# A change to a kernel

A Trainium2 kernel in raw Bass. Each change is traced through the code before it is run; then its result is given, and at the end why.

## The inputs

The reference program's inputs, by name, type and shape:

~~~text
L0_attn_hidden_states: float32 [8, 256, 128]
L0_attn_in_proj_w: float32 [512, 128]
L0_attn_conv_w: float32 [256, 32, 4]
L0_attn_conv_b: float32 [256]
L0_attn_ln_g: float32 [256]
L0_attn_ln_b: float32 [256]
L0_attn_fc_w: float32 [128, 256]
L0_attn_fc_b: float32 [128]
L0_attn_cproj_w: float32 [256, 128]
L0_attn_cproj_b: float32 [256]
L0_attn_out_w: float32 [128, 256]
L0_ffn_gate_w: float32 [8, 128]
L0_ffn_w1: float32 [8, 128, 352]
L0_ffn_w2: float32 [8, 352, 128]
L0_ffn_w3: float32 [8, 128, 352]
L1_attn_Wqkv: float32 [128, 384]
L1_attn_bqkv: float32 [384]
L1_attn_Wout: float32 [128, 128]
L1_attn_bout: float32 [128]
L1_attn_omega: float32 [8, 32]
L1_ffn_w1_w: float32 [512, 128]
L1_ffn_w1_s: float32 [512]
L1_ffn_w2_w: float32 [512, 128]
L1_ffn_w2_s: float32 [512]
L1_ffn_h1_w: float32 [512, 512]
L1_ffn_h1_s: float32 [512]
L1_ffn_h2_w: float32 [512, 512]
L1_ffn_h2_s: float32 [512]
L1_ffn_w3_w: float32 [128, 512]
L1_ffn_w3_s: float32 [128]
~~~

## The kernel

This version passes the check below. Parts that the changes do not touch are left out, as marked.

~~~python
import numpy as np
import concourse.bass as bass
from concourse import mybir
from contextlib import ExitStack
P = 128
BATCHES, SEQ, D = 8, 256, 128
TOKENS = BATCHES * SEQ
TILES = SEQ // P
INNER, TAPS, GROUPS = 256, 4, 8
PAD = TAPS - 1
GROUP_WIDTH = INNER // GROUPS
EXPERTS, TOP_K, HIDDEN = 8, 2, 352
HIDDEN_TILES = -(-HIDDEN // P)
SLOT_TILES = TOKENS * TOP_K // P + EXPERTS - 1
DUMMY_TILES = EXPERTS - 1
FULL_AFTER = ((4, 9), (6, 6))
AHEAD = sum(n for _, n in FULL_AFTER)
PHASE_ENDS = [b for b, _ in FULL_AFTER] + [TOKENS // 256]
PHASE_TILES = [n for _, n in FULL_AFTER] + [SLOT_TILES - AHEAD]
PHASE_FIRST = [sum(PHASE_TILES[:k]) for k in range(len(PHASE_TILES))]
PHASES = len(PHASE_TILES)
STEP_K = TILES * TOP_K
WIDE = D + 2
AT_SCORE, AT_DEST = D, D + 1
ANSWERS = TOKENS * TOP_K + (EXPERTS + DUMMY_TILES) * P
RING = 11
EARLY_BATCHES = 4
FIRST_TILES = TOKENS // BATCHES * EARLY_BATCHES * TOP_K // P + EXPERTS - 1 - FULL_AFTER[0][1]
FIRST_END = AHEAD + FIRST_TILES
REGION = TOKENS + P
ROWS = EXPERTS * REGION + DUMMY_TILES * P
HEADS, FEATS = 16, 32
HEAD_DIM = D // HEADS
GROUP_HEADS = P // FEATS
HEAD_GROUPS = HEADS // GROUP_HEADS
FF = 512
FF_TILES = FF // P
ATTENTION_STEPS, MLP_LAG = 12, 3
EARLY = 2
FLY = 3
EPS = 1e-5
ROUTE_BANK = (6, 6, 6, 6, 6, 6, 6, 7)
AT_RANK = SEQ + 32
AT_COUNT = AT_RANK + TILES * EXPERTS
TABLE_STEPS = 16
SPLIT_AT = (15, 17, 19, 21, 27, 29, 31, 33)
EXPERTS_AT = {0: (0, 1), 1: (2, 3), 2: (4, 5), 3: (6,), 4: (7,)}
LOW_FIRST = {2: 2, 3: 4, 4: 6, 5: 7}
LOW_LAST = {1: (0, 1), 2: (3,), 3: (5,)}
C_IDENT, C_BEFORE, C_KVMASK = 0, P, 2 * P
C_IOTA = C_KVMASK + 2 * FEATS
C_BASE = C_IOTA + EXPERTS
C_UPTO = C_BASE + EXPERTS
C_TILE = C_UPTO + EXPERTS * EXPERTS
C_ROW = C_TILE + SLOT_TILES
MEMSETS = 5
C_TINY = C_ROW + SLOT_TILES
C_DEST = C_TINY + 1
C_SPLIT = C_DEST + BATCHES * TILES * TOP_K
C_ALL = C_SPLIT + 3
def steps(engine, count, lag, step, ahead=0, first=0, left=0):
    for i in range(first, lag + 1):
        step(i)
    with engine.Fori(lag + 1, count - ahead) as i:
        step(i)
    for i in range(count - ahead, count + lag - left):
        step(i)
def attention(step, first=0, end=ATTENTION_STEPS):
    for s in range(first, end):
        step(s)
def alone(engine, carrier):
    engine.sem_inc(carrier, 1)
def live(n, count):
    return not isinstance(n, int) or 0 <= n < count
def wait(engine, semaphore, value):
    if not isinstance(value, int) or value > 0:
        engine.wait_ge(semaphore, value)
def build(nc, A, out):
# ... lines 79 to 82 left out
    with ctx:
# ... lines 84 to 119 left out
        before = sb("before", [P, P], bf16)
        ones_bf = sb("ones_bf", [P, P], bf16)
        ones = sb("ones", [P, FEATS])
        minus_half = sb("minus_half", [P, TILES])
        eps = sb("eps", [P, TILES])
# ... lines 125 to 141 left out
        touched = sb("touched", [P, 1])
# ... lines 143 to 223 left out
        x2T = work[:, 1, SEQ:]
        rden, att = work[:, 2, SEQ:], work[:, 3, 0:SEQ]
        x2_hi, x2_lo = ([w[:, n, 0:SEQ] for n in range(2)] for w in (xT_hi, xT_lo))
# ... lines 227 to 234 left out
        def g_rooms(b):
            return (x3T_hi[:, 0:FF_TILES, :], x3T_lo[:, 0:FF_TILES, :]) if isinstance(b, int) and b == BATCHES - 1 else (g_hi, g_lo)
# ... lines 237 to 244 left out
        ps = ctx.enter_context(nc.psum_tensor("ps", [P, 8, 512], fp32))
# ... lines 246 to 250 left out
        def qk_ps(b, part):
            return ps[:, 7 if isinstance(b, int) and b == 0 and part == 0 else 1, (1 - part) * SEQ:(2 - part) * SEQ]
        def first_bank(i, m):
            return opening_bank[m] if isinstance(i, int) and i == 0 else in_bank[m]
        def half_bank(bank, m):
            return ps[:, bank + m % 2, m // 2 * SEQ:(m // 2 + 1) * SEQ]
        def second_bank(b, m):
            return ps[:, 4 + (m + 2) % 4, 0:SEQ] if isinstance(b, int) and b == 0 else half_bank(4, m)
# ... lines 259 to 266 left out
        mo = sems("mo", "tr hi lo up act1 hid hid_tr hidT down out stored_ahead")
# ... lines 268 to 270 left out
        at = sems("at", "ones sum1 res mv rstd x2 tr x2T lo qk st v_mm v_tok"
# ... lines 272 to 279 left out
        def _(sp):
# ... lines 281 to 289 left out
            for half, sem in enumerate((ld["w13_a"], ld["w13_b"])):
                part = slice(half * EXPERTS // 2, (half + 1) * EXPERTS // 2)
                sp.dma_start(w13[:, part, :], A["w13"][:, part, :]).then_inc(sem, 16)
# ... lines 293 to 344 left out
            load_answers(0)
            load_rows(SLOT_TILES - 2, 1)
            load_answers(1)
            load_rows(SLOT_TILES - 1, 1)
            load_answers(2)
            load_answers(3)
            for j in range(FLY):
                sp.wait_ge(mo_out[j], 16 * ((SLOT_TILES - AHEAD) // FLY))
            for b in range(EARLY_BATCHES, BATCHES):
                load_answers(b)
            def store(b):
                sp.wait_ge(ff["out"], b + 1)
                sp.dma_start(out.rearrange("(b t p) d -> b p t d", t=TILES, p=P)[b],
                             f_out.rearrange("p (t d) -> p t d", d=D)).then_inc(ff["stored"], 16)
            steps(sp, BATCHES - 1, 0, store)
            for t in range(TILES):
                sp.wait_ge(ff["out"], BATCHES + t)
                sp.dma_start(out.rearrange("(b t p) d -> b t p d", t=TILES, p=P)[BATCHES - 1, t],
                             f_out[:, t * D:(t + 1) * D]).then_inc(ff["stored"], 16)
            sp.wait_ge(ff["stored"], 16 * (BATCHES + 1))
        @block.gpsimd
        def _(pool):
            pool.memset(ones[:, :], 1.0).then_inc(wt["memset"], 1)
            pool.memset(ones_bf[:, :], 1.0).then_inc(wt["memset"], 1)
            pool.memset(ones_all, 1.0).then_inc(wt["memset"], 1)
            pool.memset(minus_half[:, :], -0.5).then_inc(wt["memset"], 1)
            pool.memset(eps[:, :], EPS).then_inc(wt["memset"], 1)
            def inverse_root(sem_mv, sem, n, mv_, veps_, rstd_, tiles):
                pool.wait_ge(sem_mv, 2 * n)
                wait(pool, sem, 2 * n - 2)
                nc.gpsimd.tensor_tensor(veps_[:, 0:tiles], mv_[:, 0:tiles, 1], eps[:, 0:tiles], ALU.add).then_inc(sem, 1)
                pool.wait_ge(sem, 2 * n - 1)
                for t in range(0, tiles, TILES):
                    last = nc.gpsimd.tensor_tensor(rstd_[:, t:t + TILES], veps_[:, t:t + TILES], minus_half[:, :], ALU.pow)
                last.then_inc(sem, 1)
            pool.wait_ge(wt["memset"], MEMSETS)
            pool.wait_ge(ld["const"], 16)
            nc.gpsimd.tensor_copy(rows_of[:, :, :, AT_DEST].bitcast(u32),
                                  const[:, C_DEST:C_SPLIT].bitcast(u32).rearrange("p (b r) -> p b r", b=BATCHES)).then_inc(wt["memset"], 1)
            pool.wait_ge(wt["memset"], MEMSETS + 1)
            def scatter(b, some):
                phase = sum(b >= end for end in PHASE_ENDS)
                for r in some:
                    nc.gpsimd.indirect_dma_start(
                        routed[:, :], bass.IndirectOffsetOnAxis(ap=row[:, b, r:r + 1], axis=0),
                        rows_of[:, b, r, :], None).then_inc(sent_of[phase], 16)
            def norm_root(b):
                if live(b, BATCHES):
                    wait(pool, g0["pre"], b - 1)
                    inverse_root(g0["mv"], g0["rstd"], b + 1, mv_h, veps_h, rstd_hs[:, b % 2, :], TILES)
            def first_root(b):
                if live(b, BATCHES):
                    inverse_root(g0["mv1"], g0["rstd1"], b + 1, mv_of[b % 2], veps, rstd_of[b % 2], TILES)
            def scatter_some(b, some):
                if live(b, BATCHES):
                    pool.wait_ge(g0["kept"], b + 1)
                    pool.wait_ge(g0["score"], b + 1)
                    pool.wait_ge(g0["row"], b + 1)
                    alone(pool, carrier["pool"])
                    scatter(b, some)
            def route_step(i):
                norm_root(i - 1)
                scatter_some(i - 4, range(2, 4))
                first_root(i - 2)
                scatter_some(i - 3, range(0, 2))
# ... lines 410 to 421 left out
            def split_qk(i):
# ... lines 423 to 425 left out
                else:
                    pool.wait_ge(wt["att_hi"], 1)
                    nc.gpsimd.tensor_tensor(qk_lo[:, :, :], qk_w[:, :, :], qk_hi[:, :, :].bitcast(fp32), ALU.subtract).then_inc(wt["att_lo"], 1)
            def split_ff_in(i):
# ... lines 430 to 432 left out
                else:
                    pool.wait_ge(wt["fi_hi"], 1)
                    nc.gpsimd.tensor_tensor(fi_lo, ff_in, fi_hi.bitcast(fp32), ALU.subtract).then_inc(wt["fi_lo"], 1)
# ... lines 436 to 438 left out
            def split_bout(n):
# ... lines 440 to 446 left out
                elif n in (2, 5):
                    nc.gpsimd.tensor_tensor(rest, bout[:, :] if n == 2 else rest, part, ALU.subtract).then_inc(at["bout3"], 1)
# ... lines 449 to 470 left out
            def answers_sum(b):
                if live(b, BATCHES):
                    pool.wait_ge(at_got[b], 16)
                    wait(pool, at["res"], b)
                    nc.gpsimd.tensor_tensor(sum1[:, :, :], got(b)[:, :, 0, :], got(b)[:, :, 1, :], ALU.add).then_inc(at["sum1"], 1)
            def x2_residual(b):
                if live(b, BATCHES):
                    pool.wait_ge(at["sum1"], b + 1)
                    wait(pool, at["x2"], b - 1)
                    nc.gpsimd.tensor_tensor(res2_of[b % 2][:, :].rearrange("p (t d) -> p t d", d=D), sum1[:, :, :],
                                            x_kept[:, b, :, :], ALU.add).then_inc(at["res"], 1)
            def low_x2(b):
                if live(b, BATCHES):
                    pool.wait_ge(at["x2T"], b + 1)
                    wait(pool, at["qk"], 2 * b - 2)
                    nc.gpsimd.tensor_tensor(x2_lo[b % 2], x2T, x2_hi[b % 2].bitcast(fp32), ALU.subtract).then_inc(at["lo"], 1)
            def x2_root(b):
                if live(b, BATCHES):
                    inverse_root(at["mv"], at["rstd"], b + 1, mv_of[b % 2], veps, rstd_of[b % 2], TILES)
# ... lines 490 to 492 left out
            def attention_step(s):
                answers_sum(s)
                x3_root(s - 6)
                x2_root(s - 1)
                low_x2(s - 2)
                x2_residual(s)
            def mlp_first(i):
                pass
            def mlp_rest(i):
                b = i - 3
                if live(b, BATCHES - 1):
                    inverse_root(ff["mv"], ff["rstd"], b + 1, mv, veps, rstd, TILES)
                if live(i, BATCHES):
                    for m in range(FF_TILES // 2 if isinstance(i, int) and i in (1, BATCHES - 1) else FF_TILES):
                        pool.wait_ge(ff["a_hi"], FF_TILES * i + m + 1)
                        nc.gpsimd.tensor_tensor(a_lo[:, m, :], f_a[:, m, :], a_hi[:, m, :].bitcast(fp32), ALU.subtract).then_inc(ff["a_lo"], 1)
            for t in range(31):
                store_answers(t)
                if t >= AHEAD - 1:
                    prepare(t - AHEAD + 1)
            def attention_first():
                store_answers(31)
                answers_sum(0)
                x2_residual(0)
                store_answers(32)
                answers_sum(1)
                x2_residual(1)
                x2_root(0)
                store_answers(33)
                store_answers(34)
                x2_root(1)
                low_x2(0)
                store_answers(35)
                answers_sum(2)
                x2_residual(2)
                pool.wait_ge(wt["ff_lo"], 2 * FF_TILES)
                pool.memset(own_column, 0.0).then_inc(at["ones"], 1)
                pool.wait_ge(at["ones"], 1)
                for c in range(GROUP_HEADS):
                    last = pool.memset(own_column[:, c, c * HEAD_DIM:(c + 1) * HEAD_DIM], 1.0)
                last.then_inc(at["ones"], 1)
                store_answers(36)
                store_answers(37)
                low_x2(1)
                store_answers(38)
                x2_root(2)
                answers_sum(3)
                x2_residual(3)
                low_x2(2)
                x2_root(3)
                answers_sum(4)
                x2_residual(4)
            attention_first()
            attention(attention_step, first=5, end=ATTENTION_STEPS + 1)
            x3_root(7)
            mlp_rest(1)
            steps(pool, BATCHES, MLP_LAG, mlp_rest, ahead=1, first=EARLY)
        @block.scalar
        def _(act):
            act.dma_start(w_gate[:, :], A["w_gate"]).then_inc(ld["front"], 16)
            for tile, src in ((ln_gb, "ln_gb"), (fc_b, "fc_b"), (cproj_b, "cproj_b"), (gate_wT, "gate_wT")):
                act.dma_start(tile[:, :], A[src]).then_inc(ld["conv"], 16)
            act.wait_ge(wt["memset"], MEMSETS)
            nc.scalar.activation(touched[:, :], ones[:, 0:1], ACT.Silu)
            act.wait_ge(ld["front"], 16 * 3)
            nc.scalar.activation(front_hi[:, TAPS, :], w_gate[:, :], ACT.Copy).then_inc(wt["front_hi"], 1)
            def front_high(t):
                act.wait_ge(wt["conv_mm"], t + 1)
                nc.scalar.activation(front_hi[:, 0:TAPS, t * P:(t + 1) * P].rearrange("p k (g o) -> p k g o", o=GROUP_WIDTH),
                                     front_of(t), ACT.Copy).then_inc(wt["front_hi"], 1)
            def high_part(b):
                if b <= 1:
                    act.wait_ge(ld["x"] if b else ld["x_first"], 16)
                wait(act, g0["front"], b - 1)
                nc.scalar.activation(xT_hi[:, b % 2, :], xT_in[:, b, :], ACT.Copy).then_inc(g0["x_hi"], 1)
            def gate_of(b):
                act.wait_ge(g0["front"], b + 1)
                wait(act, g0["h"], b)
                nc.scalar.activation(gate[:, :, :], front_ps[b % 2][:, :, INNER:], ACT.Silu).then_inc(g0["gate"], 1)
            high_part(0)
# ... lines 573 to 586 left out
            def exps_of(b):
                if live(b, BATCHES):
                    act.wait_ge(g0["below"], b + 1)
                    wait(act, g0["score"], b)
                    nc.scalar.activation(exps[:, :, :], below[:, :, :], ACT.Exp).then_inc(g0["exps"], 1)
# ... lines 592 to 595 left out
            def conv_step(i):
# ... lines 597 to 600 left out
                if live(i - 3, BATCHES):
                    exps_of(i - 3)
                    nc.scalar.activation(touched[:, :], ones[:, 0:1], ACT.Silu)
# ... lines 604 to 658 left out
            def biased_and_squared(b, part):
                if live(b, BATCHES):
                    act.wait_ge(at["qk"], 2 * b + part + 1)
# ... lines 662 to 667 left out
            def key_exps(b):
                if live(b, BATCHES):
                    act.wait_ge(at["kf"], b + 1)
                    wait(act, at["kv_mm"], b)
                    nc.scalar.activation(kp[:, :, :, :].rearrange("p g t f -> p g (t f)"), features, ACT.Exp).then_inc(at["kp"], 1)
            def query_exps(b):
                if live(b, BATCHES):
                    act.wait_ge(at["qf"], b + 1)
                    wait(act, at["nd"], b)
                    nc.scalar.activation(qp[:, :, :], features, ACT.Exp).then_inc(at["qp"], 1)
            def turned_x2(b):
                if live(b, BATCHES):
                    act.wait_ge(at["tr"], b + 1)
                    wait(act, at["qk"], 2 * b - 2)
                    nc.scalar.activation(x2_hi[b % 2], ps[:, 0, 0:SEQ], ACT.Copy)
                    wait(act, at["v_mm"], b)
                    wait(act, at["lo"], b)
                    nc.scalar.activation(x2T, ps[:, 0, 0:SEQ], ACT.Copy).then_inc(at["x2T"], 1)
# ... lines 686 to 696 left out
            def mlp_first(i, tiles=range(FF_TILES)):
                if isinstance(i, int) and i == 0:
# ... lines 699 to 702 left out
                    act.wait_ge(at["lo"], BATCHES)
                    act.wait_ge(at["v_tok"], BATCHES)
                for m in tiles:
                    if live(i, BATCHES):
                        n = FF_TILES * i + m
                        act.wait_ge(ff["in_mm"], n + 1)
                        wait(act, ff["act"], n - FF_TILES + 1)
                        nc.scalar.activation(f_silu[:, m, :], ps[:, first_bank(i, m), 0:SEQ], ACT.Silu,
                                             scale=ff_s[:, 0, m:m + 1]).then_inc(ff["silu"], 1)
            def third_gelu(b, tiles):
                if live(b, BATCHES):
                    for m in tiles:
                        act.wait_ge(ff["h2_mm"], FF_TILES * b + m + 1)
                        wait(act, ff["out_mm"], b)
                        nc.scalar.activation(f_last[:, m, :], half_bank(6, m), ACT.Gelu,
                                             scale=ff_s[:, 3, m:m + 1]).then_inc(ff["g2"], 1)
            def second_gelu(b, tiles):
                if live(b, BATCHES):
                    for m in tiles:
                        n = FF_TILES * b + m
                        act.wait_ge(ff["h1_mm"], n + 1)
                        wait(act, ff["g_lo"], n - FF_TILES + 1)
                        nc.scalar.activation(f_g[:, m, :], second_bank(b, m), ACT.Gelu,
                                             scale=ff_s[:, 2, m:m + 1]).then_inc(ff["g1"], 1)
            def mlp_rest(i):
                for pair in range(0, FF_TILES, 2):
                    third_gelu(i - 2, (pair, pair + 1))
                    second_gelu(i - 1, (pair, pair + 1))
            def mlp_step(i):
                mlp_first(i)
                mlp_rest(i)
            expert_step(39)
            turned_x2(0)
            expert_step(40)
            biased_and_squared(0, 0)
            expert_step(41)
            turned_x2(1)
            expert_step(42)
            biased_and_squared(0, 1)
            key_exps(0)
            biased_and_squared(1, 0)
            query_exps(0)
            turned_x2(2)
            biased_and_squared(1, 1)
            key_exps(1)
            biased_and_squared(2, 0)
            attention(attention_step, first=4, end=ATTENTION_STEPS - 1)
            nc.scalar.activation(touched[:, :], ones[:, 0:1], ACT.Silu)
            mlp_first(0)
            mlp_first(1, (0, 1))
            high_x3(6)
            mlp_first(1, (2,))
            second_gelu(0, range(FF_TILES))
            mlp_first(1, (3,))
            mlp_first(2)
            third_gelu(0, (0, 1))
            second_gelu(1, (0, 1))
            high_x3(7)
            third_gelu(0, (2, 3))
            second_gelu(1, (2, 3))
            steps(act, BATCHES, MLP_LAG, mlp_step, first=MLP_LAG, left=3)
            third_gelu(6, (0, 1))
            second_gelu(7, (0, 1))
            second_gelu(7, (2, 3))
            third_gelu(6, (2, 3))
            third_gelu(7, range(FF_TILES))
            nc.scalar.activation(touched[:, :], ones[:, 0:1], ACT.Sqrt)
            for t in range(TILES):
                act.wait_ge(ff["mv"], 2 * (BATCHES + t))
                nc.scalar.activation(veps[:, t:t + 1], mv[:, t, 1:2], ACT.Sqrt, bias=eps[:, t:t + 1]).then_inc(ff["deviation"], 1)
        @block.vector
        def _(dve):
# ... lines 775 to 777 left out
            def split(hi, lo, src, sem_hi, sem_lo, n):
                V.tensor_copy(hi, src).then_inc(sem_hi, 1)
                dve.wait_ge(sem_hi, n)
                V.tensor_tensor(lo, src, hi.bitcast(fp32), ALU.subtract).then_inc(sem_lo, 1)
            def row_sums(src, stats_, tiles, width, sem):
                for t in range(tiles):
                    last = V.bn_stats(stats_[:, t, :], src[:, t * width:(t + 1) * width])
                last.then_inc(sem, 1)
            def row_moments(stats_, mv_, tiles, sem, n):
                dve.wait_ge(sem, 2 * n - 1)
                alone(dve, carrier["dve"])
                for t in range(tiles):
                    last = V.bn_aggr(mv_[:, t, :], stats_[:, t, :])
                last.then_inc(sem, 1)
            def moments(src, stats_, mv_, tiles, width, sem, n):
                row_sums(src, stats_, tiles, width, sem)
                row_moments(stats_, mv_, tiles, sem, n)
            def normalise(dst, src, mv_, rstd_, tiles, width, sem):
                for t in range(tiles):
                    cols = slice(t * width, (t + 1) * width)
                    last = V.tensor_scalar(dst[:, cols], src[:, cols], mv_[:, t, 0:1], rstd_[:, t:t + 1],
                                           ALU.subtract, ALU.mult)
                last.then_inc(sem, 1)
            def normalise_rows(b, src, mv_, rstd_, sem):
                for t in range(TILES):
                    last = V.scalar_tensor_tensor(x_kept[:, b, t, :], src[:, t * D:(t + 1) * D], mv_[:, t, 0:1],
                                                  rstd_[:, t:t + 1].to_broadcast([P, D]), ALU.subtract, ALU.mult)
                last.then_inc(sem, 1)
# ... lines 806 to 813 left out
            def low_part(b):
                dve.wait_ge(g0["x_hi"], b + 1)
                wait(dve, g0["front"], b - 1)
                V.tensor_tensor(xT_lo[:, b % 2, :], xT_in[:, b, :], xT_hi[:, b % 2, :].bitcast(fp32), ALU.subtract).then_inc(g0["x_lo"], 1)
            dve.wait_ge(wt["front_hi"], 1)
            V.tensor_tensor(front_lo[:, TAPS, :], w_gate[:, :], front_hi[:, TAPS, :].bitcast(fp32), ALU.subtract).then_inc(wt["front_lo"], 1)
            low_part(0)
            for t in range(2):
                dve.wait_ge(wt["front_hi"], t + 2)
                V.tensor_tensor(front_lo[:, 0:TAPS, t * P:(t + 1) * P].rearrange("p k (g o) -> p k g o", o=GROUP_WIDTH), front_of(t),
                                front_hi[:, 0:TAPS, t * P:(t + 1) * P].bitcast(fp32).rearrange("p k (g o) -> p k g o", o=GROUP_WIDTH),
                                ALU.subtract).then_inc(wt["front_lo"], 1)
# ... lines 826 to 830 left out
            V.tensor_copy(before[:, :], const[:, C_BEFORE:C_BEFORE + P]).then_inc(wt["before"], 1)
            V.tensor_scalar(base_row[:, :, :], const[:, C_BASE:C_BASE + EXPERTS].unsqueeze(1).to_broadcast([P, TILES, EXPERTS]),
                            ident[:, 0:1], None, ALU.mult).then_inc(wt["before"], 1)
            V.tensor_copy(first_rows[:, :], const[:, C_ROW:C_ROW + max(PHASE_TILES)]).then_inc(wt["before"], 1)
# ... lines 835 to 837 left out
            def split3(parts, src, whole, part, rest, sem):
                if src is not whole:
                    V.tensor_copy(whole, src).then_inc(wt["small"], 1)
                V.tensor_copy(parts, src).then_inc(sem, 1)
                if src is not whole:
                    dve.wait_ge(wt["small"], 3)
                dve.wait_ge(sem, 1)
                V.tensor_scalar(part, parts, less[0], None, ALU.mult).then_inc(sem, 1)
                dve.wait_ge(sem, 2)
                V.tensor_tensor(rest, whole, part, ALU.subtract).then_inc(sem, 1)
                dve.wait_ge(sem, 3)
                V.tensor_copy(parts, rest).then_inc(sem, 1)
                dve.wait_ge(sem, 4)
                V.tensor_scalar(part, parts, less[1], None, ALU.mult).then_inc(sem, 1)
                dve.wait_ge(sem, 5)
                V.tensor_tensor(rest, rest, part, ALU.subtract).then_inc(sem, 1)
                dve.wait_ge(sem, 6)
                V.tensor_scalar(parts, rest, less[2], None, ALU.mult).then_inc(sem, 1)
            whole_b = conv_b[:, :]
            split3(conv_b3[:, :], whole_b, whole_b, b_part, b_rest, wt["conv_b3"])
            def small_weights():
                dve.wait_ge(wt["small_mm"], 4)
                V.scalar_tensor_tensor(fc_g[:, :, :], ps[:, 2, 0:D].unsqueeze(1).to_broadcast([P, 2, D]), -1.0 / INNER, fc_g[:, :, :],
                                       ALU.mult, ALU.add).then_inc(wt["fc_g"], 1)
                V.tensor_copy(mid_out[:, :], ps[:, 4, 0:D]).then_inc(wt["small"], 1)
                V.tensor_tensor(fc_bias[:, :], ps[:, 6, 0:1], fc_b[:, :], ALU.add).then_inc(wt["small"], 1)
# ... lines 864 to 874 left out
            def best_at(b):
# ... lines 876 to 881 left out
                V.tensor_tensor(below[:, :, :], top[:, :, :], top[:, :, 0:1].to_broadcast([P, TILES, EXPERTS]),
                                ALU.subtract).then_inc(g0["below"], 1)
# ... lines 884 to 889 left out
            def mark_both(b):
                dve.wait_ge(g0["choice"], 4 * b + 3)
                wait(dve, g0["rank_mm"], b)
                V.tensor_tensor(either[:, :, :], by_choice[:, :, 0, :], by_choice[:, :, 1, :], ALU.add).then_inc(g0["choice"], 1)
            def add_first(b):
                dve.wait_ge(g0["choice"], 4 * b + 4)
                wait(dve, g0["carry"], b)
                V.tensor_tensor(earlier[:, 1, :], earlier[:, 0, :], either[:, 0, :], ALU.add).then_inc(g0["added"], 1)
            count_ps = [ps[:, n, AT_COUNT:AT_COUNT + EXPERTS] for n in ROUTE_BANK]
            def read_counts(b):
                phase = PHASE_ENDS.index(b + 1)
                if phase == 0:
                    dve.wait_ge(wt["before"], 10)
                    V.tensor_scalar(need_i[:, :], count_ps[b], float(P - 1), None, ALU.add).then_inc(tb["rest"], 1)
                else:
                    dve.wait_ge(tb["step"], TABLE_STEPS * phase)
                if b == BATCHES - 1:
                    V.tensor_tensor(ends[:, :], count_ps[b], base, ALU.add).then_inc(tb["ends"], 1)
                V.tensor_scalar(n_tiles_i[:, :], count_ps[b], float(P - 1) if b == BATCHES - 1 else 0.0, None, ALU.add).then_inc(tb["step"], 1)
            tri = const[:, C_UPTO:C_UPTO + EXPERTS * EXPERTS].rearrange("p (a b) -> p a b", b=EXPERTS)
            def share_tiles(phase):
# ... lines 911 to 914 left out
                V.tensor_tensor(avail[:, :], n_tiles[:, :], taken[:, 0:EXPERTS], ALU.subtract).then_inc(tb["step"], 1)
# ... lines 916 to 922 left out
                V.tensor_tensor(share[:, :], upto[:, 1:], upto[:, 0:EXPERTS], ALU.subtract).then_inc(tb["step"], 1)
            def list_tiles(phase):
# ... lines 925 to 929 left out
                V.scalar_tensor_tensor(skip_rows[:, :], share[:, :], -float(P), region_step[:, :], ALU.mult, ALU.add).then_inc(tb["step"], 1)
# ... lines 931 to 939 left out
                V.tensor_tensor(start_t[:, mine], start_f[:, 0:n], first_rows[:, 0:n], ALU.add).then_inc(tb["ready"], 1)
                V.tensor_tensor(taken[:, 0:EXPERTS], taken[:, 0:EXPERTS], share[:, :], ALU.add).then_inc(tb["step"], 1)
                dve.wait_ge(tb["step"], at + 6)
                V.tensor_tensor(region_step[:, :], taken[:, 1:EXPERTS + 1], taken[:, 0:EXPERTS], ALU.subtract).then_inc(tb["step"], 1)
                dve.wait_ge(tb["ready"], phase + 1)
                V.tensor_scalar(first_rows[:, :], const[:, C_TILE:C_TILE + max(PHASE_TILES)], taken[:, 0:1], float(P), ALU.add,
                                ALU.mult).then_inc(tb["step"], 1)
                dve.wait_ge(tb["step"], at + 7)
                V.tensor_scalar(region_step[:, :], region_step[:, :], float(P), float(REGION), ALU.mult, ALU.add).then_inc(tb["step"], 1)
            def first_shares():
# ... lines 950 to 953 left out
                V.tensor_tensor(first_share[:, :], need[:, :], taken[:, 0:EXPERTS], ALU.subtract).then_inc(tb["rest"], 1)
# ... lines 955 to 957 left out
                V.tensor_tensor(taken[:, EXPERTS:2 * EXPERTS], taken[:, 0:EXPERTS], first_share[:, :], ALU.add).then_inc(tb["rest"], 1)
            def first_steps():
                dve.wait_ge(tb["rest"], 5)
                V.tensor_tensor(upto_p[:, :, :], tri, first_share[:, :].unsqueeze(1).to_broadcast([P, EXPERTS, EXPERTS]), ALU.mult).then_inc(tb["rest"], 1)
                V.tensor_tensor(step_2[:, :], taken[:, 1:], taken[:, 0:2 * EXPERTS], ALU.subtract).then_inc(tb["rest"], 1)
# ... lines 963 to 965 left out
                V.tensor_tensor(step_2[:, 0:EXPERTS], step_2[:, 0:EXPERTS], first_share[:, :], ALU.subtract).then_inc(tb["rest"], 1)
                dve.wait_ge(tb["rest"], 9)
                V.scalar_tensor_tensor(step_2[:, :], step_2[:, :], float(P), region_2[:, :], ALU.mult, ALU.add).then_inc(tb["rest"], 1)
            def share_rest():
# ... lines 970 to 974 left out
                V.tensor_tensor(share[:, :], n_tiles[:, :], taken[:, EXPERTS:2 * EXPERTS], ALU.subtract).then_inc(tb["step"], 1)
                dve.wait_ge(tb["step"], at + 3)
                V.tensor_tensor(upto_p[:, :, :], tri, share[:, :].unsqueeze(1).to_broadcast([P, EXPERTS, EXPERTS]), ALU.mult).then_inc(tb["step"], 1)
                V.scalar_tensor_tensor(step_2[:, EXPERTS:], share[:, :], -float(P), step_2[:, EXPERTS:], ALU.mult, ALU.add).then_inc(tb["step"], 1)
# ... lines 979 to 981 left out
                V.tensor_scalar(upto_2[:, EXPERTS + 1:], upto_2[:, EXPERTS + 1:], upto_2[:, EXPERTS:EXPERTS + 1], None, ALU.add).then_inc(tb["step"], 1)
# ... lines 983 to 1002 left out
            def rest_list(at, n, regions, mine):
# ... lines 1004 to 1007 left out
                V.tensor_tensor(start_t[:, mine], start_f[:, 0:n], first_rows[:, 0:n], ALU.add).then_inc(tb["ready"], 1)
            def place(b):
# ... lines 1010 to 1015 left out
                V.tensor_tensor(earlier[:, 0, :], earlier[:, 1, :], either[:, 1, :], ALU.add).then_inc(g0["carry"], 1)
# ... lines 1017 to 1027 left out
            def weigh_and_place(b):
# ... lines 1029 to 1038 left out
                V.tensor_tensor(earlier[:, 0, :], earlier[:, 1, :], either[:, 1, :], ALU.add).then_inc(g0["carry"], 1)
# ... lines 1040 to 1058 left out
            def residual(b):
# ... lines 1060 to 1063 left out
                V.tensor_tensor(res_of[b % 2][:, 0:SEQ], ps[:, 7, 0:SEQ], x_in[:, b, :], ALU.add).then_inc(g0["res"], 1)
# ... lines 1065 to 1067 left out
            def first_norm(b):
                dve.wait_ge(g0["rstd1"], 2 * (b + 1))
                for t in range(TILES):
                    last = V.tensor_scalar(x_kept[:, b, t, :], res_of[b % 2][:, t * D:(t + 1) * D], mv_of[b % 2][:, t, 0:1],
                                           rstd_of[b % 2][:, t:t + 1], ALU.subtract, ALU.mult)
# ... lines 1073 to 1079 left out
            def low_part_of_expert(e):
                dve.wait_ge(wt["moe_hi"], e + 1)
                V.tensor_tensor(w13_lo[:, e, :], w13[:, e, :], w13_hi[:, e, :].bitcast(fp32), ALU.subtract).then_inc(wt["moe_lo"], 1)
# ... lines 1083 to 1114 left out
            def low_row(t):
                if live(t, SLOT_TILES):
                    dve.wait_ge(mo["hi"], t + 1)
                    wait(dve, mo["up"], t - FLY + 1)
                    V.tensor_tensor(rT_lo[:, t % FLY, :], ps[:, 0, 0:P], rT_hi[:, t % FLY, :].bitcast(fp32),
                                    ALU.subtract).then_inc(mo["lo"], 1)
# ... lines 1121 to 1167 left out
            gated_row(5)
            turned_row(3)
            def odd_part(n, lo):
                V.reduce_max(odd[:, n:n + 1], lo.bitcast(u32), axis=AX.X).then_inc(wt["odd_any"], 1)
            def expert_step(t):
                low_row(t)
                gated_row(t - 1)
                turned_row(t - 3)
                if t - 1 in SPLIT_AT:
                    r = SPLIT_AT.index(t - 1)
                    dve.wait_ge(wt["ff_hi"], r + 1)
                    V.tensor_tensor(fh_lo[:, r, :], ff_h[r // FF_TILES][:, r % FF_TILES, :], fh_hi[:, r, :].bitcast(fp32),
                                    ALU.subtract).then_inc(wt["ff_lo"], 1)
                if t - 2 in SPLIT_AT:
                    r = SPLIT_AT.index(t - 2)
                    dve.wait_ge(wt["ff_lo"], r + 1)
                    odd_part(r, fh_lo[:, r, :])
                if t == 31:
                    dve.wait_ge(wt["fi_lo"], 1)
                    odd_part(2 * FF_TILES, fi_lo.rearrange("p k o -> p (k o)"))
            for t in range(7, 10):
                expert_step(t)
                list_rest(t - 7)
            for t in range(10, 36):
                expert_step(t)
            def odd_weights():
                dve.wait_ge(wt["odd_any"], 2 * FF_TILES + 1)
                V.tensor_scalar(odd_any[:, :], odd[:, :], 0.0, None, ALU.not_equal).then_inc(wt["odd_any"], 1)
            def odd_count():
                dve.wait_ge(wt["odd_mm"], 1)
                V.tensor_reduce(odd_i[:, :], ps[0:FEATS, 3, 0:2 * FF_TILES + 1], axis=AX.X, op=ALU.max).then_inc(wt["odd_i"], 1)
            def x2_moments(b):
                if live(b, BATCHES):
                    dve.wait_ge(at["res"], b + 1)
                    moments(res2_of[b % 2], stats_of[b % 2], mv_of[b % 2], TILES, D, at["mv"], b + 1)
            def x2_norm(b):
                if live(b, BATCHES):
                    dve.wait_ge(at["rstd"], 2 * b + 2)
                    normalise_rows(b, res2_of[b % 2], mv_of[b % 2], rstd_of[b % 2], at["x2"])
            def biased_v(b):
                if live(b, BATCHES):
                    if b == 0:
                        dve.wait_ge(at["ones"], 2)
                    dve.wait_ge(at["v_mm"], b + 1)
                    wait(dve, at["kv_mm"], b - 1)
                    by_group = "p (t g c) -> p t g c"
                    for t in range(TILES):
                        last = V.tensor_tensor(v_rooms[:, b % 2, t, :, 0:FEATS],
                                               ps[:, 2, t * D:(t + 1) * D].rearrange("p (g c) -> p g c", c=FEATS),
                                               bv[:, :].rearrange("p (g c) -> p g c", c=FEATS), ALU.add)
                    last.then_inc(at["v_tok"], 1)
            def own_sums(b):
                if live(b, BATCHES):
                    dve.wait_ge(at["kv_mm"], b + 1)
                    wait(dve, at["nd"], b)
                    V.transpose(kv_turned, ps[:, 2, SEQ:]).then_inc(at["kv_turned"], 1)
                    dve.wait_ge(at["kv_turned"], b + 1)
                    own = kv_turned[:, 0:HEAD_GROUPS * (FEATS + HEAD_DIM)].rearrange("p (g c) -> p g c", c=FEATS + HEAD_DIM)[:, :, 0:HEAD_DIM]
                    V.tensor_tensor(kvT.rearrange("p g (h d) -> p g h d", d=HEAD_DIM),
                                    own.unsqueeze(2).to_broadcast([P, HEAD_GROUPS, GROUP_HEADS, HEAD_DIM]),
                                    const[:, C_KVMASK:C_KVMASK + FEATS].rearrange("p (h d) -> p h d", d=HEAD_DIM).unsqueeze(1).to_broadcast(
                                        [P, HEAD_GROUPS, GROUP_HEADS, HEAD_DIM]), ALU.mult).then_inc(at["kv"], 1)
# ... lines 1230 to 1239 left out
            def x3_residual(b):
                if live(b, BATCHES):
# ... lines 1242 to 1244 left out
                    V.tensor_tensor(by_tile(f_res), by_tile(ps[:, 3, 0:SEQ]), x_kept[:, b, :, :], ALU.add).then_inc(at["res3"], 1)
# ... lines 1246 to 1253 left out
            def low_x3(b):
                if live(b, BATCHES):
                    dve.wait_ge(at["x3_hi"], b + 1)
                    V.tensor_tensor(x3T_lo[:, b, :], ps[:, 0, SEQ:], x3T_hi[:, b, :].bitcast(fp32), ALU.subtract).then_inc(at["x3_lo"], 1)
# ... lines 1258 to 1270 left out
            def mlp_first(i, tiles=range(FF_TILES)):
                for m in tiles:
                    if live(i, BATCHES):
                        n = FF_TILES * i + m
                        dve.wait_ge(ff["silu"], n + 1)
                        wait(dve, ff["a_lo"], FF_TILES * i if isinstance(i, int) and i == 2 else n - FF_TILES + 1)
                        V.scalar_tensor_tensor(f_a[:, m, :], ps[:, first_bank(i, m), SEQ:], ff_s[:, 1, m:m + 1],
                                               f_silu[:, m, :], ALU.mult, ALU.mult).then_inc(ff["act"], 1)
            def shared_low_parts(b):
                for m in range(FF_TILES // 2, FF_TILES):
                    dve.wait_ge(ff["a_hi"], FF_TILES * b + m + 1)
                    V.tensor_tensor(a_lo[:, m, :], f_a[:, m, :], a_hi[:, m, :].bitcast(fp32), ALU.subtract).then_inc(ff["a_lo"], 1)
            def mlp_rest(i):
                b = i - 3
                if isinstance(b, int) and b == BATCHES - 1:
                    last_rows(b)
                elif live(b, BATCHES):
                    dve.wait_ge(ff["out_mm"], b + 1)
                    wait(dve, ff["out"], b)
                    V.tensor_tensor(by_tile(f_res), by_tile(ps[:, 0, 0:TILES * D]), x_kept[:, b, :, :], ALU.add).then_inc(ff["res"], 1)
# ... lines 1291 to 1297 left out
                if isinstance(i, int) and i == BATCHES - 1:
                    shared_low_parts(i)
            def last_rows(b):
                wait(dve, ff["out"], b)
                for t in range(TILES):
                    rows, tile = f_res[:, t * D:(t + 1) * D], b + t
                    dve.wait_ge(ff["out_mm"], tile + 1)
                    V.tensor_tensor(rows, ps[:, t, 0:D], x_kept[:, b, t, :], ALU.add).then_inc(ff["res"], 1)
# ... lines 1306 to 1310 left out
                    V.tensor_scalar(minus_half_var[:, t:t + 1], mv[:, t, 1:2], EPS, -0.5, ALU.add, ALU.mult)
                dve.wait_ge(ff["stored"], 16 * b)
                for t in range(TILES):
# ... lines 1314 to 1320 left out
                    V.scalar_tensor_tensor(rstd[:, t:t + 1], step_of[:, t:t + 1], 1.5, rstd[:, t:t + 1],
                                           ALU.add, ALU.mult).then_inc(ff["rstd"], 1)
                    dve.wait_ge(ff["rstd"], newton + 3)
                    V.tensor_scalar(f_out[:, t * D:(t + 1) * D], f_res[:, t * D:(t + 1) * D], mv[:, t, 0:1], rstd[:, t:t + 1],
                                    ALU.subtract, ALU.mult).then_inc(ff["out"], 1)
            def low_parts_of_second(b, tiles=range(FF_TILES)):
                for m in tiles:
                    if live(b, BATCHES):
                        n = FF_TILES * b + m
                        dve.wait_ge(ff["g1"], n + 1)
                        if not isinstance(b, int) or b < BATCHES - 1:
                            wait(dve, ff["h2_mm"], FF_TILES * b)
                        hi, lo = g_rooms(b)
                        split(hi[:, m, :], lo[:, m, :], f_g[:, m, :], ff["g_hi"], ff["g_lo"], n + 1)
            def parts_of_first(i):
                for m in range(FF_TILES):
                    dve.wait_ge(ff["act"], FF_TILES * i + m + 1)
                    split(a_hi[:, m, :], a_lo[:, m, :], f_a[:, m, :], ff["a_hi"], ff["a_lo"], FF_TILES * i + m + 1)
            def high_parts_of_first(i, tiles=range(FF_TILES)):
                for m in tiles:
                    if live(i, BATCHES):
                        n = FF_TILES * i + m
                        dve.wait_ge(ff["act"], n + 1)
                        wait(dve, ff["h1_mm"], FF_TILES * i)
                        V.tensor_copy(a_hi[:, m, :], f_a[:, m, :]).then_inc(ff["a_hi"], 1)
            def mlp_step(i):
                mlp_first(i)
                mlp_rest(i)
            expert_step(36)
            expert_step(37)
            x2_moments(0)
            expert_step(38)
            x2_norm(0)
            expert_step(39)
            x2_moments(1)
            expert_step(40)
            x2_norm(1)
            expert_step(41)
            x2_moments(2)
            odd_weights()
            biased_v(0)
            x2_norm(2)
            x2_moments(3)
            biased_v(1)
            odd_count()
            own_sums(0)
            x2_norm(3)
            x2_moments(4)
            attention(attention_step, first=5, end=ATTENTION_STEPS + 1)
            mlp_first(0, (0, 1))
            x3_residual(7)
            mlp_first(0, (2, 3))
            parts_of_first(0)
            mlp_first(1, (0, 1, 2))
            x3_moments(7)
            low_parts_of_second(0)
            high_parts_of_first(1, (0, 1, 2))
            mlp_first(1, (3,))
            high_parts_of_first(1, (3,))
            shared_low_parts(1)
            mlp_first(2, (0, 1))
            low_x3(6)
            x3_norm(7)
            mlp_first(2, (2, 3))
            low_parts_of_second(1, (0, 1))
            low_x3(7)
            low_parts_of_second(1, (2, 3))
            high_parts_of_first(2)
            steps(dve, BATCHES, MLP_LAG, mlp_step, ahead=1, first=MLP_LAG)
        @block.tensor
        def _(pe):
            mm, transpose = nc.tensor.matmul, nc.tensor.transpose
            def mm3(dst, lhs, rhs, start, stop):
                mm(dst, lhs[0], rhs[0], start=start, stop=False)
                mm(dst, lhs[0], rhs[1], start=False, stop=False)
# ... lines 1396 to 1546 left out
            def row_transpose(t):
                if live(t, SLOT_TILES):
                    pe.wait_ge(mo_in[t % FLY], 16 * (t // FLY + 1))
                    wait(pe, mo["lo"], t)
                    transpose(ps[:, 0, 0:P], routed_row(t)[:, 0:D], ident).then_inc(mo["tr"], 1)
            def up_products(u):
                if live(u, SLOT_TILES):
# ... lines 1554 to 1556 left out
                    if u == SLOT_TILES - 1:
                        pe.wait_ge(mo["lo"], u + 1)
# ... lines 1559 to 1598 left out
            gate_logits(6)
            row_transpose(3)
            up_products(2)
            hidden_transposes(0)
            x1_transposes(7)
            rank_of_rows(6)
            row_transpose(4)
            up_products(3)
            gate_logits(7)
            hidden_transposes(1)
            down_product(0)
            row_transpose(5)
            rank_of_rows(7)
            up_products(4)
            hidden_transposes(2)
            down_product(1)
            def expert_step(t):
                row_transpose(t)
                up_products(t - 1)
                hidden_transposes(t - 3)
                down_product(t - 4)
            for t in range(6, 39):
                expert_step(t)
            def odd_weights():
                pe.wait_ge(wt["odd_any"], 2 * FF_TILES + 2)
                pe.wait_ge(mo["hid"], SLOT_TILES)
                mm(ps[0:FEATS, 3, 0:2 * FF_TILES + 1], ones[:, :], odd_any[:, :], start=True, stop=True).then_inc(wt["odd_mm"], 1)
            def x2_transposes(b):
                if live(b, BATCHES):
                    pe.wait_ge(at["x2"], b + 1)
                    wait(pe, at["x2T"], b)
                    wait(pe, at["x3_lo"], b - 4)
                    if b == 0:
                        pe.wait_ge(g0["x1T"], BATCHES)
                        pe.wait_ge(g0["row"], BATCHES)
                        pe.wait_ge(tb["ready"], PHASES)
                    for t in range(TILES):
                        last = transpose(ps[:, 0, t * P:(t + 1) * P], x_kept[:, b, t, :], ident)
                    last.then_inc(at["tr"], 1)
            def values(b):
                if live(b, BATCHES):
                    pe.wait_ge(at["x2T"], b + 1)
                    wait(pe, at["v_tok"], b)
                    wait(pe, at["kv_turned"], b - 1)
                    if b == 0:
                        pe.wait_ge(mo["act1"], SLOT_TILES)
                    for t in range(TILES):
                        last = mm(ps[:, 2, t * D:(t + 1) * D], x2T[:, t * P:(t + 1) * P], wv[:, :], start=True, stop=True)
                    last.then_inc(at["v_mm"], 1)
            def keys_or_queries(b, part):
                if live(b, BATCHES):
                    pe.wait_ge(at["lo"], b + 1)
                    wait(pe, at["st"], 2 * b + part)
                    if b == 0:
                        pe.wait_ge(wt["att_lo"], 1)
                    w = 1 - part
                    mm3(qk_ps(b, part), (qk_hi[:, w, :], qk_lo[:, w, :]),
                        (x2_hi[b % 2], x2_lo[b % 2]), True, True).then_inc(at["qk"], 1)
            group_rows = [slice(g * FEATS, (g + 1) * FEATS) for g in range(HEAD_GROUPS)]
            def key_features(b):
                if live(b, BATCHES):
                    pe.wait_ge(at["st"], 2 * b + 1)
# ... lines 1661 to 1716 left out
            def x3_transposes(b):
                if live(b, BATCHES):
                    pe.wait_ge(at["x3"], b + 1)
                    wait(pe, at["x3_lo"], b)
                    pe.wait_ge(at["x2T"], min(b + 5, BATCHES))
# ... lines 1722 to 1739 left out
            def first_layer(i, tiles, exact):
                pe.wait_ge(at["x3_lo"], i + 1)
                for m in tiles:
                    n = FF_TILES * i + m
                    if not isinstance(i, int) or i > 0:
                        wait(pe, ff["act"], (1 if isinstance(i, int) and i == 1 else n, n - 3, n - 3, n - 2)[m])
# ... lines 1746 to 1750 left out
            def square_layer(layer, b, tiles, x_hi, x_lo, ready, read, done, exact):
# ... lines 1752 to 1754 left out
                for m in tiles:
                    rows = slice(m * P, (m + 1) * P)
                    dst = half_bank(6, m) if layer else second_bank(b, m)
                    if layer or not isinstance(b, int) or b > 0:
# ... lines 1759 to 1764 left out
            def square_layer_by_rows(layer, tiles, x_hi, x_lo, ready, done, exact):
                for k in range(FF_TILES):
                    pe.wait_ge(ready, k + 1)
                    for m in tiles:
# ... lines 1769 to 1774 left out
            def second_layer(b, tiles, exact):
                square_layer(0, b, tiles, a_hi, a_lo, ff["a_lo"], ff["g1"], ff["h1_mm"], exact)
            def third_layer(b, tiles, exact):
                square_layer(1, b, tiles, *g_rooms(b), ff["g_lo"], ff["g2"], ff["h2_mm"], exact)
            def output_layer(b):
                wait(pe, ff["res"], b)
                if isinstance(b, int) and b == BATCHES - 1:
# ... lines 1782 to 1795 left out
            def mlp_ready():
# ... lines 1797 to 1802 left out
                pe.wait_ge(at["x2T"], BATCHES)
# ... lines 1804 to 1807 left out
            def mlp_rest(i, exact=False):
                if isinstance(i, int) and i == 3:
# ... lines 1810 to 1877 left out
def layouts(a):
# ... lines 1879 to 1927 left out
    c[:, C_BEFORE:C_BEFORE + P] = np.triu(np.ones((P, P)), 1)
# ... lines 1929 to 1932 left out
    c[:, C_UPTO:C_TILE] = np.tril(np.ones((EXPERTS, EXPERTS))).reshape(-1)
# ... lines 1934 to 1961 left out
~~~

## The check

Each version is built for the chip and then run in the instruction-level simulator with its race detector on. The run must end, and the outputs must be finite and agree with the reference within bounds. A version can fail by a data race, a semaphore race, a deadlock, NaN or inf, wrong values, a read of memory that it has not written, or a refusal by the build. The simulator fills memory that was never written with NaN and refuses most reads of bytes that still belong to an earlier tile.

## Change 1, to the kernel above

~~~diff
--- before.py
+++ after.py
@@ -372,11 +372,7 @@
             def inverse_root(sem_mv, sem, n, mv_, veps_, rstd_, tiles):
                 pool.wait_ge(sem_mv, 2 * n)
                 wait(pool, sem, 2 * n - 2)
-                nc.gpsimd.tensor_tensor(veps_[:, 0:tiles], mv_[:, 0:tiles, 1], eps[:, 0:tiles], ALU.add).then_inc(sem, 1)
-                pool.wait_ge(sem, 2 * n - 1)
-                for t in range(0, tiles, TILES):
-                    last = nc.gpsimd.tensor_tensor(rstd_[:, t:t + TILES], veps_[:, t:t + TILES], minus_half[:, :], ALU.pow)
-                last.then_inc(sem, 1)
+                nc.gpsimd.tensor_scalar(rstd_[:, 0:tiles], mv_[:, 0:tiles, 1], EPS, -0.5, ALU.add, ALU.pow).then_inc(sem, 2)
             pool.wait_ge(wt["memset"], MEMSETS)
             pool.wait_ge(ld["const"], 16)
             nc.gpsimd.tensor_copy(rows_of[:, :, :, AT_DEST].bitcast(u32),
~~~

### Trace

1. The diff has one hunk, in `inverse_root` on the GpSimd queue.
 - Removed: the add into `veps_` with its +1, the wait for `2 * n - 1`, and the loop of `pow` against `minus_half` with its +1.
 - Added: one `tensor_scalar` from `mv_[:, 0:tiles, 1]` to `rstd_[:, 0:tiles]`, with immediates `EPS` and `-0.5`, ops add then pow, and `.then_inc(sem, 2)`.
 - Semaphores touched: `g0["rstd"]`, `g0["rstd1"]`, `at["rstd"]`, `ff["rstd"]`, and whichever one the left-out `x3_root` body uses. No PSUM is touched and no allocation changes.

2. Arithmetic. The old result was (var + eps) to the power in `minus_half`, set by `pool.memset(minus_half[:, :], -0.5)`; `eps` was set to `EPS`. The new one does add first and pow second, with the same two constants. `normalise` uses the same two-op form, `ALU.subtract, ALU.mult`, in operand order. Is the order reversed? No: op0 takes `EPS` and op1 takes `-0.5`. An fp32 immediate of 1e-5 equals the memset value in fp32. Values agree up to rounding.

3. Shapes. For `tiles = TILES = 2`, the input is [128, 2] with a step over the moment pair, and the output is [128, 2]. For `rstd_hs[:, b % 2, :]` the slice `0:2` is also [128, 2]. The old loop covered `0:tiles` in groups of 2; one instruction covers the same columns when `tiles` is a multiple of 2. Any wider call is in left-out lines, but the old add already used `0:tiles` on `mv_`. Shapes close.

4. Operand legality. Are all operands in memory GpSimd can reach? `mv_` was read and `rstd_` written by GpSimd before, so both are SBUF; the scalars are immediates and need no tile. ALU `pow` was already issued on this engine, though as `tensor_tensor`. The Trainium skill does not say whether `pow` is excluded from GpSimd's `tensor_scalar`; no printed line refuses it. This remains a residual build risk, not a finding.

5. Increment size. The Trainium skill's opening guidance, under Key Constraints, says compute semaphores increment by 1. Here a compute instruction increments by 2. Does anything printed reject that? `.then_inc(sem, 16)` shows that the argument takes other values, but for DMAs; every printed compute increment is 1. The builder's treatment of 2 is not shown. This is the main doubt, and it cannot be followed to a refusal from the code.

6. Counts, `n = 1`: `pool.wait_ge(sem_mv, 2)`; `wait(pool, sem, 0)` emits nothing; sem goes 0 to 2. `first_norm(0)` waits `2 * (0 + 1)` = 2, and `x2_norm(0)` waits `2 * 0 + 2` = 2. Middle, `n = 4`: the pool waits 6 and the semaphore goes to 8; `x2_norm(3)` waits 8. Last, `n = 8`: waits 14, goes to 16; `x2_norm(7)` waits 16. The loop form stays symbolic in `n` and the total per call is still 2, so no deadlock follows.

7. Semaphore race. Could a wait be met by different increments? One pool instruction supplies each step of 2, and `wait(pool, sem, 2 * n - 2)` orders it after the preceding one. A left-out wait for an odd value within such a step would be met by the step to the next even value, which comes with the rstd write as well: later than before, never earlier. Could waiting later close a cycle? The removed pow depended only on the add, so the even value needs nothing further from another engine. Closed.

8. Races on `mv_` and `rstd_`. The first access to `mv_` starts under the same two waits. The `rstd_` write moves from after the add to immediately after those waits; is a reader still active? The add waited on no other engine, so the old write had the same cross-engine prerequisites. For `rstd_hs`, `wait(pool, g0["pre"], b - 1)` precedes the call. For `mv_of[b % 2]`, release by an odd count can only become later. The read now finishes with the count of 2.

9. Removed traffic. `veps_` is no longer written by the pool. ACT's final `nc.scalar.activation(veps[:, t:t + 1], ...)` writes its own columns before signalling `ff["deviation"]`, and it loses only an earlier conflicting writer. Who else reads `veps`? No other printed reader exists. `eps` is still the Sqrt bias; both memsets remain, so `MEMSETS` = 5 still holds. The removed self-wait protected only `veps_`, which has gone.

10. GpSimd neighbours. The Trainium skill warns that consecutive Pool instructions are not a barrier between Q7 cores. This instruction reads and writes each partition in place across lanes, so no core reads another's output; its input comes from VectorE under `sem_mv`. Closed.

11. Weighing. Values, counts and orders all hold. The riskiest new access is the earlier `rstd_` write, closed by the unchanged `pool.wait_ge(sem_mv, 2 * n)` and `wait(pool, sem, 2 * n - 2)`. The remaining risk is a build refusal over the increment of 2 or the op. The forecast is a pass.

Verdict before the run: it passes the check (chance of passing: 72 in 100).

### Result

The version was refused by the build.

~~~text
AssertionError: tensor_scalar on nc.gpsimd: op0=add and op1=pow must each be one of bypass, add, subtract, mult, max, min, is_equal, is_gt, is_ge, is_le, is_lt, the Pool engine's TENSOR_SCALAR op set (neuron-cc: NCC_IXCG966 "Instruction engine check failed (Pool)"; a bit-vector op pair is a Vector-engine-only form there, NCC_IBIR766). not_equal and the bit-vector ops run on nc.vector.tensor_scalar; divide, pow, mod and abs_max on neither engine's tensor_scalar
  line 410, in _: route_step(i)
  line 402, in route_step: norm_root(i - 1)
  line 390, in norm_root: inverse_root(g0["mv"], g0["rstd"], b + 1, mv_h, veps_h, rstd_hs[:, b % 2, :], TILES)
  line 375, in inverse_root: nc.gpsimd.tensor_scalar(rstd_[:, 0:tiles], mv_[:, 0:tiles, 1], EPS, -0.5, ALU.add, ALU.pow).then_inc(sem, 2)
~~~

## Why change 1 failed

Another version passed the same check. Against the failing version (the hunks that bear on the fault; 7 others are left out):

~~~diff
--- before.py
+++ after.py
@@ -372,7 +373,11 @@
             def inverse_root(sem_mv, sem, n, mv_, veps_, rstd_, tiles):
                 pool.wait_ge(sem_mv, 2 * n)
                 wait(pool, sem, 2 * n - 2)
-                nc.gpsimd.tensor_scalar(rstd_[:, 0:tiles], mv_[:, 0:tiles, 1], EPS, -0.5, ALU.add, ALU.pow).then_inc(sem, 2)
+                nc.gpsimd.tensor_tensor(veps_[:, 0:tiles], mv_[:, 0:tiles, 1], eps[:, 0:tiles], ALU.add).then_inc(sem, 1)
+                pool.wait_ge(sem, 2 * n - 1)
+                for t in range(0, tiles, TILES):
+                    last = nc.gpsimd.tensor_tensor(rstd_[:, t:t + TILES], veps_[:, t:t + TILES], minus_half[:, :], ALU.pow)
+                last.then_inc(sem, 1)
             pool.wait_ge(wt["memset"], MEMSETS)
             pool.wait_ge(ld["const"], 16)
             nc.gpsimd.tensor_copy(rows_of[:, :, :, AT_DEST].bitcast(u32),
~~~

The changed line issues `nc.gpsimd.tensor_scalar(..., EPS, -0.5, ALU.add, ALU.pow)`. The message states the rule that decides the case: on the Pool engine both ops of a `tensor_scalar` must come from bypass, add, subtract, mult, max, min and five comparisons. `ALU.add` is in that set, `ALU.pow` is not. The message adds that `pow` runs on neither engine's `tensor_scalar`, so moving the line to the Vector queue would not help.

The refusal comes while the builder traces the Pool program: `route_step` calls `norm_root`, which calls `inverse_root` with `g0["mv"]`. No semaphore value, shape or schedule enters into it.

The repair's printed hunk restores the two `tensor_tensor` steps: the add of `eps` into `veps_`, the wait for `2 * n - 1`, and the `pow` against `minus_half`. `pow` remains on the same engine, but in the tensor-tensor form, which the passing kernel builds. That removes the refused instruction itself, so it cures the fault.

The message says nothing about `.then_inc(sem, 2)`. Whether the builder accepts an increment of 2 on a compute instruction is not run to an answer here.

On a chip. The build refuses this version, so no program exists and nothing reaches a chip.

The trace in hindsight. Step 4 met the deciding place and went past it: "no printed line refuses it. This remains a residual build risk, not a finding." It took the legality of `pow` in `tensor_tensor` as weak support for `pow` in `tensor_scalar`, although an op set belongs to an instruction form and an engine. The printed code gave a strong hint: the passing kernel fills a constant tile with `pool.memset(minus_half[:, :], -0.5)` and spends two instructions and a self-wait on what one scalar instruction would do. The `dve` code's final `rstd` uses `1.5`, `minus_half_var` and multiplications, and ACT uses `Sqrt`; no printed `tensor_scalar` of the passing kernel uses `pow`. The exact set is in no skill page.

Step 5 ranked the increment of 2 as "the main doubt"; the message does not mention it. Step 10's "in place" is loose, since input and output are different tiles, but the lanes do stay in their partitions. The counts in step 6 are right: 2, 8 and 16 after the calls for `n` of 1, 4 and 8.

To carry over. When a Pool `tensor_tensor` with a constant tile is folded into a `tensor_scalar` with immediates, check each ALU op against that instruction's own op set; here `pow` is accepted in the first form and refused in the second.
